# A change to a kernel

A Trainium2 kernel in Tile for eight cores. Each change is traced through the code before it is run; then its result is given, and at the end why.

## The kernel

This version passes the check below. Parts that the changes do not touch are left out, as marked.

~~~python
import concourse.bass as bass
import concourse.tile as tile
from concourse import mybir
from concourse.masks import make_identity
DT = mybir.dt
BF = DT.bfloat16
F32 = DT.float32
AF = mybir.ActivationFunctionType
ALU = mybir.AluOpType
AX = mybir.AxisListType
GROUPS = [list(range(8))]
NT = 2304
HS = 31
RT = 62
NTL = 38
NPAD = RT * NTL
NKP = 4
NQ = 5
PIECES = [(0, 2016), (2016, 2304)]
def input_shard_spec():
    ax = ("core_a", "core_b", "hbm")
    return {
        "L0_conv_mask": (ax, None, None),
        "L0_conv_Wq": (None, ax),
        "L0_conv_Wk": (None, ax),
        "L0_conv_bq": (ax,),
        "L0_conv_bk": (ax,),
        "L0_conv_Wv": (None, ax),
        "L0_conv_bv": (ax,),
        "L0_conv_dw_w": (None, None, None, ax),
        "L0_conv_dw_b": (ax,),
    }
def kernel(tc, ins, outs):
    nc = tc.nc
    pid = nc.partition_id()
    half = pid % 2
    bo = pid // 2
    x = ins["x"]
    xf = x[:, :, :, :].rearrange("b h w c -> (b h w) c")
    outf = outs[0][:, :, :, :].rearrange("b h w c -> (b h w) c")
    const = tc.sbuf_pool(name="const", bufs=1)
    cp = const.__enter__()
    dram = tc.tile_pool(name="dram", bufs=1, space=bass.MemoryType.DRAM)
    dp = dram.__enter__()
    def cct(shape, dtype, name):
        return cp.tile(shape, dtype, name=name)
    ident = cct([128, 128], BF, "ident")
    make_identity(nc, ident[:])
    identf = cct([128, 128], F32, "identf")
    nc.gpsimd.tensor_copy(identf[:], ident[:])
    ones = cct([128, 128], BF, "ones")
    nc.gpsimd.memset(ones[:], 1.0)
    onesf = cct([128, 128], F32, "onesf")
# ... lines 54 to 59 stand in the diff
    C = cct([128, NT], BF, "c")
    QX1 = cct([128, 2, NPAD], BF, "qx1")
    dm = cct([128, 2, 32], BF, "dm")
    Osb = cct([128, NPAD], BF, "osb")
    LPo = cct([128, NT], BF, "LPo")
    OT = cct([128, NT], BF, "OT")
    LT = cct([8, NT], BF, "LT")
    sendP = dp.tile([8, 16, NT], BF, name="sendP")
    sendO = [dp.tile([8, 16, n1 - n0], BF, name=f"sendO{j}") for j, (n0, n1) in enumerate(PIECES)]
    sendL = [dp.tile([8, n1 - n0], BF, name=f"sendL{j}") for j, (n0, n1) in enumerate(PIECES)]
    mask = ins["L0_conv_mask"]
    def load_kp(t):
        for h in range(2):
            m0 = t * RT + HS * h
            r = min(HS, NT - m0)
            if r > 0:
                for p in range(2):
# ... lines 77 to 104 stand in the diff
        def rot4(dst, src, eng):
            for s, f in ((0, 1.0), (1, 0.25)):
                eng.tensor_scalar_mul(dst[:, 0, s, :], src[:, s, :], f)
                d2 = dst[:, 1, s, :].rearrange("p (i two) -> p i two", two=2)
                s2 = src[:, s, :].rearrange("p (i two) -> p i two", two=2)
# ... lines 110 to 118 stand in the diff
        nc.vector.tensor_copy(BR[:, 3], brow[:, 3:4, :].to_broadcast([1, 8, 16]))
        bps = ps.tile([128, 4], F32, name="bps", tag="small")
        for k in range(4):
            nc.tensor.matmul(bps[:, k:k + 1], lhsT=BR[:, k].rearrange("p a b -> p (a b)"), rhs=ones[0:1, 0:1], start=True, stop=True)
# ... lines 123 to 159 stand in the diff
        ga = pp.tile([128, 2, 4], F32, name="ga")
        nc.vector.tensor_copy(ga[:].rearrange("p a b -> p (a b)"), gps[:])
        vr = pp.tile([128, 4], F32, name="vr")
# ... lines 163 to 261 stand in the diff
                    for s in range(2):
                        nc.sync.dma_start(out=sendP[2 * b + s, :, c * 1152:(c + 1) * 1152], in_=LPs[64 * c + 16 * b:64 * c + 16 * b + 16, :])
            with tc.collective(replica_groups=GROUPS, shared_outs=[LPo[:]], sems=1) as cc:
                (recv,) = cc.sems
                n = cc.remote_dma_broadcast_einops(LPo[:], sendP[:], remote_sem=recv, rearrange="R S c n -> S (R c) n")
                cc.wait_inc(recv, n, acquire=[LPo[:]])
        out.append(send)
        return out
    def exchange(j):
        n0, n1 = PIECES[j]
        for b in range(4):
            for s in range(2):
                nc.sync.dma_start(out=sendO[j][2 * b + s], in_=Osb[32 * b:32 * b + 16, n0:n1])
                nc.sync.dma_start(out=sendL[j][2 * b + s:2 * b + s + 1, :], in_=Osb[32 * b + 16:32 * b + 17, n0:n1])
        with tc.collective(replica_groups=GROUPS, shared_outs=[OT[:, n0:n1], LT[:, n0:n1]], sems=1) as cc:
            (recv,) = cc.sems
            n = cc.remote_dma_broadcast_einops(OT[:, n0:n1], sendO[j][:], remote_sem=recv, rearrange="R S c n -> S (R c) n")
            n += cc.remote_dma_broadcast_einops(LT[:, n0:n1], sendL[j][:], remote_sem=recv, rearrange="R S n -> S R n")
# ... lines 280 to 286 stand in the diff
        def build_q(t):
            nc.gpsimd.tensor_mul(Q[t % NQ][:], QX1[:, :, t * RT:t * RT + 32].unsqueeze(2).to_broadcast([128, 2, 2, 32]),
                                 dm[:].unsqueeze(1).to_broadcast([128, 2, 2, 32]))
        def s1_item(t, c):
            w = 512 if c < 4 else 256
            ns = nset(t)
            if c == 0:
                MX[t] = mp.tile([128, 2, 5], F32, name="mx")
            a = s1p.tile([128, 2, 512], F32, name="s1")
            for h in range(ns):
                for p in range(2):
                    nc.tensor.matmul(a[64 * p:64 * p + 64, h, 0:w], lhsT=Q[t % NQ][64 * h:64 * h + 64, p].rearrange("k b n -> k (b n)"),
                                     rhs=KP[t % NKP][64 * h:64 * h + 64, p, c * 512:c * 512 + w], start=True, stop=True)
            nc.vector.reduce_max(MX[t][:, 0:ns, c], a[:, 0:ns, 0:w], axis=AX.X)
            if c == 4:
                MR[t] = mp.tile([128, 2], BF, name="m2")
# ... lines 303 to 309 stand in the diff
            for h in range(ns):
                nc.sync.dma_start(out=Q[t % NQ][64 * h + 32:64 * h + 33].rearrange("o p b n -> o (p b n)"), in_=mr[h:h + 1, :])
        def st_item(t, k):
            ns = nset(t)
            if k == 0:
                P_[t] = ptp.tile([128, 2, 18, 4, 32], BF, name="P")
            nm = 4 if k < 4 else 2
            aa = [stp.tile([128, 4, 4, 32], F32, name="st") for _ in range(ns)]
            for j in range(nm):
                i = 4 * k + j
                for p in range(2):
                    for h in range(ns):
                        for u in range(2):
                            nc.tensor.matmul(aa[h][64 * u:64 * u + 64, j, 2 * p:2 * p + 2], lhsT=KP[t % NKP][64 * h:64 * h + 64, p, i * 128 + 64 * u:i * 128 + 64 * u + 64],
                                             rhs=Q[t % NQ][64 * h:64 * h + 64, p], start=True, stop=True)
            for h in range(ns):
# ... lines 326 to 363 stand in the diff
    def ct(shape, dtype, name):
        return lp_.tile(shape, dtype, name=name)
    XR = ct([128, 18, 128], F32, "xr")
    wo = ct([128, 128], BF, "wo")
    nc.gpsimd.dma_start(out=wo[:], in_=ins["L0_conv_Wo"][:, :])
    bor = ct([1, 128], BF, "bor")
    nc.gpsimd.dma_start(out=bor[:], in_=ins["L0_conv_bo"][:].unsqueeze(0))
    with tc.sbuf_pool(name="xrp", bufs=1) as pp, tc.psum_pool(name="xrps", bufs=2) as ps:
        xo = pp.tile([128, 18, 128], BF, name="xo")
        nc.gpsimd.dma_start(out=xo[:], in_=xf[bass.ds(bo * NT, NT), :].rearrange("(i p) c -> p i c", p=128))
        for g in range(6):
            pj = ps.tile([128, 3, 128], F32, name="pj4", tag="pj")
            for i in range(3):
                k = g * 3 + i
                nc.tensor.matmul(pj[:, i, :], lhsT=LPo[:, k * 128:(k + 1) * 128], rhs=wo[:], start=True, stop=False)
                nc.tensor.matmul(pj[:, i, :], lhsT=ones[0:1, :], rhs=bor[:], start=False, stop=False)
                nc.tensor.matmul(pj[:, i, :], lhsT=ident[:], rhs=xo[:, k, :], start=False, stop=True)
            nc.scalar.copy(XR[:, g * 3:(g + 1) * 3, :], pj[:])
    E8 = ct([8, 8, 16], BF, "E8")
    nc.gpsimd.tensor_copy(E8[:], ident[0:8, 0:8].unsqueeze(2).to_broadcast([8, 8, 16]))
    T = ct([128, 18, 128], F32, "T")
    tn = ct([128, 18, 128], BF, "tn")
    tnT = ct([128, NT], BF, "tnT")
    VB = ct([128, 18, 130], BF, "VB")
    QP = ct([128, 1152], BF, "QP")
    T2o = ct([128, 9, 128], F32, "T2o")
    def small_ln(pool, src, ntile, out_fn, eps, name):
        mvv = pool.tile([128, ntile, 2], F32, name=name + "mv")
        for i in range(ntile):
            stt = pool.tile([128, 6], F32, name=name + "st", tag=name + "st", bufs=4)
            nc.vector.bn_stats(stt[:], src[:, i, :])
            nc.vector.bn_aggr(mvv[:, i, :], stt[:])
        r = pool.tile([128, ntile], F32, name=name + "r")
        nc.scalar.activation(r[:], mvv[:, :, 1], AF.Ln, bias=eps[:])
        nc.scalar.activation(r[:], r[:], AF.Exp, scale=-0.5)
        nm = pool.tile([128, ntile], F32, name=name + "nm")
        nc.vector.tensor_mul(nm[:], mvv[:, :, 0], r[:])
        nc.vector.tensor_scalar_mul(nm[:], nm[:], -1.0)
        for i in range(ntile):
            out_fn(i, nm[:, i:i + 1], r[:, i:i + 1])
    with tc.sbuf_pool(name="p2", bufs=1) as pp, tc.psum_pool(name="p2ps", bufs=2) as ps:
        wqk = pp.tile([128, 3, 128], BF, name="wqk")
        nc.gpsimd.dma_start(out=wqk[:, 0, :], in_=ins["L1_attn_Wq"][:, :])
        nc.gpsimd.dma_start(out=wqk[:, 1, :], in_=ins["L1_attn_Wk"][:, :])
        nc.gpsimd.dma_start(out=wqk[:, 2, :], in_=ins["L1_attn_Wv"][:, :])
        brw = pp.tile([1, 2, 128], BF, name="brw")
        nc.gpsimd.dma_start(out=brw[:, 0, :], in_=ins["L1_attn_bq"][:].unsqueeze(0))
        nc.gpsimd.dma_start(out=brw[:, 1, :], in_=ins["L1_attn_bv"][:].unsqueeze(0))
        wT = pp.tile([128, 2, 128], BF, name="wT")
        tp = ps.tile([128, 2, 128], BF, name="tpw", tag="tp")
        for k in range(2):
            nc.tensor.transpose(tp[:, k, :], wqk[:, k, :], ident[:])
        nc.vector.tensor_copy(wT[:], tp[:])
        gp = ps.tile([128, 128], F32, name="gp", tag="mm")
        nc.tensor.matmul(gp[:], lhsT=wT[:, 0, :], rhs=wT[:, 1, :], start=True, stop=True)
        G = pp.tile([128, 128], BF, name="G")
        nc.vector.tensor_copy(G[:], gp[:])
        bq = pp.tile([128, 1], BF, name="bq")
        bp = ps.tile([128, 1], F32, name="bp", tag="mm")
        nc.tensor.matmul(bp[:], lhsT=brw[:, 0, :], rhs=ones[0:1, 0:1], start=True, stop=True)
        nc.vector.tensor_copy(bq[:], bp[:])
        bp2 = ps.tile([128, 1], F32, name="bp2", tag="mm")
        nc.tensor.matmul(bp2[:], lhsT=wT[:, 1, :], rhs=bq[:], start=True, stop=True)
        gcol = pp.tile([128, 1], F32, name="gcol")
        nc.vector.tensor_copy(gcol[:], bp2[:])
        bvp = ps.tile([128, 128], F32, name="bvp", tag="mm")
        nc.tensor.matmul(bvp[:], lhsT=ones[0:1, :], rhs=brw[:, 1, :], start=True, stop=True)
        bvb = pp.tile([128, 128], F32, name="bvb")
        nc.vector.tensor_copy(bvb[:], bvp[:])
        RL = pp.tile([8, NT], F32, name="RL")
        RB = pp.tile([8, NT], BF, name="RB")
        AT = pp.tile([128, NT], BF, name="AT")
        for g in range(6):
            sl = slice(g * 384, (g + 1) * 384)
            nc.scalar.activation(RL[:, sl], LT[:, sl], AF.Ln)
            nc.scalar.activation(RB[:, sl], RL[:, sl], AF.Exp, scale=-1.0)
            bc = ps.tile([128, 384], F32, name="bc", tag="mm")
            nc.tensor.matmul(bc[:], lhsT=E8[:].rearrange("p a b -> p (a b)"), rhs=RB[:, sl], start=True, stop=True)
            nc.vector.tensor_tensor(AT[:, sl], OT[:, sl], bc[:], ALU.mult)
            tt = ps.tile([128, 3, 128], F32, name="tt", tag="tt")
# ... lines 444 to 447 left out
        def ln1(i, nm, r):
            if i % 2 == 0:
                nc.scalar.activation(tn[:, i, :], T[:, i, :], AF.Identity, bias=nm, scale=r)
            else:
                nc.vector.tensor_scalar(tn[:, i, :], T[:, i, :], r, nm, ALU.mult, ALU.add)
        small_ln(pp, T, 18, ln1, eps5, "l1")
        for g in range(3):
            tp = ps.tile([128, 6, 128], BF, name="tp2", tag="tp")
            for i in range(6):
                nc.tensor.transpose(tp[:, i, :], tn[:, g * 6 + i, :], ident[:])
            nc.scalar.copy(tnT[:, g * 768:(g + 1) * 768], tp[:].rearrange("p a b -> p (a b)"))
        tnO = pp.tile([128, 1152], BF, name="tnO")
        nc.vector.tensor_copy(tnO[:], tnT[:, bass.ds(half * 1152, 1152)])
        for g in range(3):
            qp_ = ps.tile([128, 384], F32, name="qp", tag="mm")
# ... lines 463 to 465 left out
        for g in range(6):
            vp = ps.tile([128, 3, 128], F32, name="vp", tag="tt")
# ... lines 468 to 470 left out
            nc.scalar.copy(VB[:, g * 3:(g + 1) * 3, 0:128], vp[:])
        nc.gpsimd.tensor_add(T2o[:], T[:, bass.ds(half * 9, 9), :], bvb[:].unsqueeze(1).to_broadcast([128, 9, 128]))
    with tc.sbuf_pool(name="p3", bufs=2) as pp, tc.psum_pool(name="p3s1", bufs=2) as s1p, \
            tc.psum_pool(name="p3st", bufs=2) as stp, tc.psum_pool(name="p3pv", bufs=1) as pvp:
        for g in range(3):
            m = pp.tile([128, 3, 3], F32, name="m")
            for j in range(3):
                q = QP[:, (g * 3 + j) * 128:(g * 3 + j + 1) * 128]
                for c in range(2):
                    a = s1p.tile([128, 1024], F32, name="a")
                    for e in range(2):
                        c0 = c * 1024 + e * 512
                        nc.tensor.matmul(a[:, e * 512:(e + 1) * 512], lhsT=q, rhs=tnT[:, c0:c0 + 512], start=True, stop=True)
                    nc.vector.reduce_max(m[:, j, c:c + 1], a[:], axis=AX.X)
# ... lines 485 to 488 left out
            nc.vector.reduce_max(m[:, :, 2], a[:, 0:3, :], axis=AX.X)
            m2 = pp.tile([128, 3], F32, name="m2")
            nc.vector.reduce_max(m2[:], m[:], axis=AX.X)
            D = pp.tile([128, 3, 128], BF, name="D")
            for j in range(3):
                nc.vector.tensor_scalar(D[:, j, :], ident[:], m2[:, j:j + 1], -1.0, ALU.mult, ALU.mult)
            P = pp.tile([128, 18, 384], BF, name="P")
            pv = pvp.tile([128, 3, 130], F32, name="pv")
            for i in range(18):
                st = stp.tile([128, 384], F32, name="st")
                nc.tensor.matmul(st[:], lhsT=tnT[:, i * 128:(i + 1) * 128], rhs=QP[:, g * 384:(g + 1) * 384], start=True, stop=False)
                nc.tensor.matmul(st[:], lhsT=ones[:], rhs=D[:].rearrange("p a b -> p (a b)"), start=False, stop=True)
                nc.scalar.activation(P[:, i, :], st[:], AF.Exp)
                for j in range(3):
                    nc.tensor.matmul(pv[:, j, 0:129], lhsT=P[:, i, j * 128:(j + 1) * 128], rhs=VB[:, i, 0:129],
                                     start=(i == 0 and j == 0), stop=i == 17, skip_group_check=True)
            rl = pp.tile([128, 3, 1], F32, name="rl")
            nc.vector.reciprocal(rl[:], pv[:, :, 128:129])
            for j in range(3):
                nc.vector.scalar_tensor_tensor(T2o[:, g * 3 + j, :], pv[:, j, 0:128], rl[:, j, :], T2o[:, g * 3 + j, :], ALU.mult, ALU.add)
# ... lines 509 to 511 left out
    with tc.sbuf_pool(name="p4", bufs=1) as pp, tc.psum_pool(name="p4ps", bufs=2) as ps:
        W1 = pp.tile([128, 8, 256], BF, name="W1")
        nc.gpsimd.dma_start(out=W1[:], in_=ins["L1_ffn_W1"][:, :, :].rearrange("e d f -> d e f"))
        W2 = pp.tile([128, 8, 2, 128], BF, name="W2")
        nc.gpsimd.dma_start(out=W2[:], in_=ins["L1_ffn_W2"][:, :, :].rearrange("e (k p) d -> p e k d", p=128))
        b1r = pp.tile([16, 128], BF, name="b1r")
        nc.gpsimd.dma_start(out=b1r[:], in_=ins["L1_ffn_b1"][:, :].rearrange("e (k p) -> (e k) p", p=128))
        b2r = pp.tile([1, 8, 128], BF, name="b2r")
        nc.gpsimd.dma_start(out=b2r[:], in_=ins["L1_ffn_b2"][:, :].unsqueeze(0))
        gbr = pp.tile([1, 2, 128], BF, name="gbr")
        nc.gpsimd.dma_start(out=gbr[:, 0, :], in_=ins["L1_ffn_gamma"][:].unsqueeze(0))
        nc.gpsimd.dma_start(out=gbr[:, 1, :], in_=ins["L1_ffn_beta"][:].unsqueeze(0))
        wrb = pp.tile([128, 8], BF, name="wrb")
        nc.gpsimd.dma_start(out=wrb[:], in_=ins["L1_ffn_Wr"][:, :])
# ... lines 526 to 528 left out
        nc.gpsimd.dma_start(out=brb[:], in_=ins["L1_ffn_br"][:].unsqueeze(0))
        br = pp.tile([1, 8], F32, name="br")
        nc.gpsimd.tensor_copy(br[:], brb[:])
        b1p = ps.tile([128, 16], BF, name="b1p", tag="tp")
        nc.tensor.transpose(b1p[:], b1r[:], ident[0:16, 0:16])
        b1 = pp.tile([128, 8, 2], F32, name="b1")
        nc.vector.tensor_copy(b1[:].rearrange("p a b -> p (a b)"), b1p[:])
        gbp = ps.tile([128, 2, 128], F32, name="gbp", tag="mm")
# ... lines 537 to 540 left out
        def ln2(i, nm, r):
            if i % 2 == 0:
                nc.scalar.activation(u[:, i, :], T2o[:, i, :], AF.Identity, bias=nm, scale=r)
            else:
                nc.vector.tensor_scalar(u[:, i, :], T2o[:, i, :], r, nm, ALU.mult, ALU.add)
        small_ln(pp, T2o, 9, ln2, eps5, "l2")
        nc.vector.tensor_copy(ub[:], u[:])
        sp = ps.tile([128, 1], F32, name="sp", tag="mm")
# ... lines 549 to 557 left out
        for g in range(3):
            tp = ps.tile([128, 3, 128], BF, name="tp3", tag="tp")
            for i in range(3):
                nc.tensor.transpose(tp[:, i, :], ub[:, g * 3 + i, :], ident[:])
            nc.vector.tensor_copy(uT[:, g * 384:(g + 1) * 384], tp[:].rearrange("p a b -> p (a b)"))
        nc.gpsimd.tensor_add(T2o[:], T2o[:], gb[:, 1:2, :].to_broadcast([128, 9, 128]))
# ... lines 564 to 566 left out
        nc.vector.tensor_scalar_mul(m5[:, 0:4], m5[:, 0:4], 1.0 / NT)
        nc.vector.tensor_copy(m5[:, 4:5], m5[:, bass.ds(bo, 1)])
        lp = ps.tile([5, 8], F32, name="lp", tag="mm")
        nc.tensor.matmul(lp[:], lhsT=m5[:], rhs=wr[:], start=True, stop=False)
        nc.tensor.matmul(lp[:], lhsT=onesf[0:1, 0:5], rhs=br[:], start=False, stop=True)
        def softmax(src, np_, w, name, scale=None):
            mxx = pp.tile([np_, 1], F32, name=name + "m")
            nc.vector.reduce_max(mxx[:], src, axis=AX.X)
# ... lines 575 to 577 left out
            nc.scalar.activation(e[:], src, AF.Exp, bias=mxx[:], accum_out=s[:])
# ... lines 579 to 584 left out
        nc.vector.tensor_scalar(sel[:, 1:2], identf[0:5, 4:5], -float(NT), float(NT), ALU.mult, ALU.add)
        rp = ps.tile([1, 2, 8], F32, name="rp", tag="mm")
# ... lines 587 to 592 left out
        nc.vector.tensor_scalar(sc[:], sc[:], 1440.0, 1.0, ALU.mult, ALU.min)
# ... lines 594 to 599 left out
        wp = ps.tile([128, 2], F32, name="wp", tag="mm")
# ... lines 601 to 616 left out
        for g in range(3):
            for f in range(4):
                hp = ps.tile([128, 384], F32, name="hp", tag="hp")
                nc.tensor.matmul(hp[:], lhsT=W1s[:, f // 2, (f % 2) * 128:(f % 2 + 1) * 128], rhs=uT[:, g * 384:(g + 1) * 384], start=True, stop=True)
                nc.scalar.activation(HT[:, f, g * 384:(g + 1) * 384], hp[:], AF.Gelu, bias=b1s[:, f // 2, f % 2:f % 2 + 1])
        R = pp.tile([128, 9, 128], F32, name="R")
        for g in range(3):
            yp = ps.tile([128, 3, 128], F32, name="yp", tag="mm")
# ... lines 625 to 631 left out
        def ln3(i, nm, r):
            nc.vector.tensor_scalar(Z[:, i, :], R[:, i, :], r, nm, ALU.mult, ALU.add)
        small_ln(pp, R, 9, ln3, eps5, "l3")
        mine = pp.tile([128, 9, 128], BF, name="mine")
        nc.vector.tensor_mul(Z[:], Z[:], gb[:, 0:1, :].to_broadcast([128, 9, 128]))
# ... lines 637 to 642 left out
        for r in range(8):
            eng = nc.sync if r % 2 == 0 else nc.scalar
            eng.dma_start(out=outf[r * 1152:(r + 1) * 1152, :].rearrange("(i p) c -> p i c", p=128),
# ... lines 646 to 649 left out
~~~

## The check

Each version is built for the chip and then run in the instruction-level simulator with its race detector on. The run must end, and the outputs must be finite and agree with the reference within bounds. A version can fail by a data race, a semaphore race, a deadlock, NaN or inf, wrong values, a read of memory that it has not written, or a refusal by the build. The simulator fills memory that was never written with NaN and refuses most reads of bytes that still belong to an earlier tile. Tile gives a tile its slot at its first write; tiles of one tag take their slots in the order in which the code first writes them, while other ready work may be reordered; a deadlock over slots is found when the kernel is built.

## Change 1, to the kernel above

~~~diff
--- before.py
+++ after.py
@@ -54,6 +54,8 @@
     nc.gpsimd.memset(onesf[:], 1.0)
     eps5 = cct([128, 1], F32, "eps5")
     nc.gpsimd.memset(eps5[:], 1e-5)
+    mhalf = cct([128, 18], F32, "mhalf")
+    nc.gpsimd.memset(mhalf[:], -0.5)
     KP = [cct([128, 2, NT], BF, f"kp{j}") for j in range(NKP)]
     Q = [cct([128, 2, 2, 32], BF, f"q{j}") for j in range(NQ)]
     VA = cct([128, 18, 4, 32], BF, "va")
@@ -77,28 +79,63 @@
                     nc.sync.dma_start(out=KP[t % NKP][64 * h + 33:64 * h + 33 + r, p, :], in_=mask[0, m0:m0 + r, :])
     pro = tc.sbuf_pool(name="pro", bufs=1)
     pp = pro.__enter__()
-    with tc.sbuf_pool(name="pro2", bufs=2) as pp2, tc.psum_pool(name="props", bufs=2) as ps:
+    with tc.sbuf_pool(name="pro2", bufs=2) as pp2, tc.psum_pool(name="props", bufs=1) as ps:
         xt = [pp2.tile([128, 18, 128], BF, name=f"xt{b}", bufs=1) for b in range(4)]
-        qs = [nc.sync, nc.scalar, nc.sync, nc.scalar]
-        for b in range(4):
-            qs[b].dma_start(out=xt[b][:], in_=xf[b * NT:(b + 1) * NT, :].rearrange("(p i) c -> p i c", i=18))
         sc2 = pp2.tile([128, 2, 18, 16], BF, name="sc2", bufs=1)
-        for k, nm in enumerate(("L0_conv_cos", "L0_conv_sin")):
-            nc.gpsimd.dma_start(out=sc2[:, k], in_=ins[nm][:, :, :].rearrange("h w d -> (h w) d").rearrange("(p i) d -> p i d", i=18))
         wsm = pp.tile([128, 2, 16], BF, name="wsm")
+        brow = pp.tile([1, 4, 16], BF, name="brow")
+        wvh = pp.tile([128, 16], BF, name="wvh")
+        dww = pp.tile([25, 16], BF, name="dww")
+        def load_x(b, eng):
+            eng.dma_start(out=xt[b][:], in_=xf[b * NT:(b + 1) * NT, :].rearrange("(p i) c -> p i c", i=18))
+        load_x(0, nc.sync)
+        load_x(1, nc.scalar)
         nc.scalar.dma_start(out=wsm[:, 0, :], in_=ins["L0_conv_Wq"][:, :])
         nc.scalar.dma_start(out=wsm[:, 1, :], in_=ins["L0_conv_Wk"][:, :])
-        brow = pp.tile([1, 4, 16], BF, name="brow")
+        for k, nm in enumerate(("L0_conv_cos", "L0_conv_sin")):
+            nc.sync.dma_start(out=sc2[:, k], in_=ins[nm][:, :, :].rearrange("h w d -> (h w) d").rearrange("(p i) d -> p i d", i=18))
+        load_x(2, nc.sync)
         for k, nm in enumerate(("L0_conv_bq", "L0_conv_bk", "L0_conv_bv", "L0_conv_dw_b")):
             nc.scalar.dma_start(out=brow[:, k, :], in_=ins[nm][:].unsqueeze(0))
-        wvh = pp.tile([128, 16], BF, name="wvh")
         nc.scalar.dma_start(out=wvh[:], in_=ins["L0_conv_Wv"][:, :])
-        dww = pp.tile([25, 16], BF, name="dww")
         nc.scalar.dma_start(out=dww[:], in_=ins["L0_conv_dw_w"][:, :, :, :].rearrange("a b o c -> (a b o) c"))
+        load_x(3, nc.scalar)
+        ONE2 = 1.0 + 16256 / 2 ** 23
+        NEG2 = -ONE2
+        def fill(eng, ap, v):
+            eng.memset(ap, {0.0: 0.0, ONE2: 1.0, NEG2: -1.0}[v])
         WB = pp.tile([128, 2, 4, 2, 4, 16], BF, name="WB")
-        nc.gpsimd.memset(WB[:], 0.0)
+        fill(nc.vector, WB[:].rearrange("p a b c d e -> p (a b c d e)"), 0.0)
+        fill(nc.vector, KP[0][:].rearrange("p a b -> p (a b)"), NEG2)
+        fill(nc.vector, QX1[:].rearrange("p a b -> p (a b)"), ONE2)
+        for h in range(2):
+            nc.vector.memset(QX1[64 * h:64 * h + 32, :, NT - HS:], 0.0)
+        gm = pp.tile([128, 128], F32, name="gm")
+        nc.gpsimd.memset(gm[:], 0.25)
+        gmv = gm[:].rearrange("p (g f) -> p g f", f=4)
+        nc.gpsimd.affine_select(out=gmv, in_=gmv, compare_op=ALU.is_ge, fill=0.0, base=0,
+                                pattern=[[-4, 32], [0, 4]], channel_multiplier=1)
+        nc.gpsimd.affine_select(out=gmv, in_=gmv, compare_op=ALU.is_ge, fill=0.0, base=3,
+                                pattern=[[4, 32], [0, 4]], channel_multiplier=-1)
+        nc.gpsimd.memset(dm[:], 0.0)
+        dsum = pp.tile([128, 2], F32, name="dsum")
+        for h in range(2):
+            r = slice(64 * h, 64 * h + 32)
+            nc.vector.reduce_sum(dsum[r, :], ident[r, r].rearrange("p (b d) -> p b d", d=16), axis=AX.X)
+            nc.gpsimd.tensor_copy(dm[r, :, 0:HS], dsum[r, :].unsqueeze(2).to_broadcast([32, 2, HS]))
+            nc.gpsimd.tensor_copy(dm[64 * h + 32:64 * h + 64, :, 0:HS], ident[64 * h + 32:64 * h + 64, 64 * h + 33:64 * h + 64].unsqueeze(1).to_broadcast([32, 2, HS]))
+        for j in range(1, NKP):
+            fill(nc.gpsimd, KP[j][:].rearrange("p a b -> p (a b)"), NEG2)
+        fill(nc.gpsimd, VA[:].rearrange("p a b c -> p (a b c)"), 0.0)
+        nc.gpsimd.memset(VA[:, :, :, 16:17], 1.0)
         WVP = pp.tile([128, 4, 2, 4, 16], BF, name="WVP")
-        nc.gpsimd.memset(WVP[:], 0.0)
+        fill(nc.gpsimd, WVP[:].rearrange("p a b c d -> p (a b c d)"), 0.0)
+        VP = pp.tile([128, 53, 52], BF, name="VP")
+        fill(nc.gpsimd, VP[:].rearrange("p a b -> p (a b)"), 0.0)
+        for b in range(4):
+            nc.gpsimd.tensor_copy(WVP[:, b, :, b, :], wvh[:].unsqueeze(1).to_broadcast([128, 2, 16]))
+        dw8 = pp.tile([25, 8, 16], BF, name="dw8")
+        nc.gpsimd.tensor_copy(dw8[:], dww[:].unsqueeze(1).to_broadcast([25, 8, 16]))
         wr4 = pp.tile([128, 2, 2, 16], BF, name="wr4")
         BR = pp.tile([1, 4, 8, 16], BF, name="BR")
         br4 = pp.tile([1, 2, 2, 16], BF, name="br4")
@@ -110,9 +147,34 @@
                 eng.tensor_scalar_mul(d2[:, :, 0], s2[:, :, 1], -f)
                 eng.tensor_scalar_mul(d2[:, :, 1], s2[:, :, 0], f)
         rot4(wr4, wsm, nc.vector)
-        rot4(br4, brow, nc.vector)
         for b in range(4):
             nc.vector.tensor_copy(WB[:, :, b, :, b, :], wr4[:])
+        mv = pp.tile([128, 4, 2], F32, name="mv")
+        xT = [pp2.tile([128, 128, 18], BF, name=f"xT{b}", bufs=1) for b in range(4)]
+        CS = [pp2.tile([128, 128, 18], BF, name=f"CS{k}", bufs=1) for k in range(2)]
+        def batch_in(b):
+            st = pp2.tile([128, 6, 6], F32, name="st")
+            for g in range(3):
+                tp = ps.tile([128, 6, 128], BF, name="tp", tag="tp", bufs=4)
+                for i in range(6):
+                    nc.tensor.transpose(tp[:, i, :], xt[b][:, g * 6 + i, :], ident[:])
+                for s in range(2):
+                    nc.vector.bn_stats(st[:, g * 2 + s, :], tp[:, s * 3:(s + 1) * 3, :].rearrange("c i p -> c (i p)"))
+                nc.scalar.copy(xT[b][:, :, g * 6:(g + 1) * 6], tp[:].rearrange("c i p -> c p i"))
+            nc.vector.bn_aggr(mv[:, b, :], st[:].rearrange("p a b -> p (a b)"))
+        def tables(k):
+            sc8 = pp2.tile([128, 18, 8, 16], BF, name="sc8", bufs=1)
+            nc.vector.tensor_copy(sc8[:], sc2[:, k].unsqueeze(2).to_broadcast([128, 18, 8, 16]))
+            for g in range(3):
+                tp = ps.tile([128, 6, 128], BF, name="tp", tag="tp", bufs=4)
+                for i in range(6):
+                    nc.tensor.transpose(tp[:, i, :], sc8[:, g * 6 + i].rearrange("p a d -> p (a d)"), ident[:])
+                nc.scalar.copy(CS[k][:, :, g * 6:(g + 1) * 6], tp[:].rearrange("c i p -> c p i"))
+        batch_in(0)
+        tables(0)
+        batch_in(1)
+        tables(1)
+        rot4(br4, brow, nc.vector)
         for r in range(2):
             nc.vector.tensor_copy(BR[:, r].rearrange("p (s b) d -> p s b d", s=2), br4[:, r].unsqueeze(2).to_broadcast([1, 2, 4, 16]))
         nc.vector.tensor_copy(BR[:, 2], brow[:, 2:3, :].to_broadcast([1, 8, 16]))
@@ -123,37 +185,11 @@
         bcol = pp.tile([128, 5], F32, name="bcol")
         nc.vector.tensor_copy(bcol[:, 0:4], bps[:])
         nc.vector.tensor_add(bcol[:, 4:5], bcol[:, 2:3], bcol[:, 3:4])
-        CS = [pp2.tile([128, 128, 18], BF, name=f"CS{k}", bufs=1) for k in range(2)]
-        for k in range(2):
-            sc8 = pp2.tile([128, 18, 8, 16], BF, name="sc8")
-            nc.vector.tensor_copy(sc8[:], sc2[:, k].unsqueeze(2).to_broadcast([128, 18, 8, 16]))
-            for g in range(3):
-                tp = ps.tile([128, 6, 128], BF, name="tp", tag="tp")
-                for i in range(6):
-                    nc.tensor.transpose(tp[:, i, :], sc8[:, g * 6 + i].rearrange("p a d -> p (a d)"), ident[:])
-                nc.scalar.copy(CS[k][:, :, g * 6:(g + 1) * 6], tp[:].rearrange("c i p -> c p i"))
-        mv = pp.tile([128, 4, 2], F32, name="mv")
-        xT = [pp2.tile([128, 128, 18], BF, name=f"xT{b}", bufs=1) for b in range(4)]
-        for b in range(4):
-            st = pp2.tile([128, 6, 6], F32, name="st")
-            for g in range(3):
-                tp = ps.tile([128, 6, 128], BF, name="tp", tag="tp")
-                for i in range(6):
-                    nc.tensor.transpose(tp[:, i, :], xt[b][:, g * 6 + i, :], ident[:])
-                nc.scalar.copy(xT[b][:, :, g * 6:(g + 1) * 6], tp[:].rearrange("c i p -> c p i"))
-                for s in range(2):
-                    nc.vector.bn_stats(st[:, g * 2 + s, :], tp[:, s * 3:(s + 1) * 3, :].rearrange("c i p -> c (i p)"))
-            nc.vector.bn_aggr(mv[:, b, :], st[:].rearrange("p a b -> p (a b)"))
-        gm = pp.tile([128, 128], F32, name="gm")
-        nc.gpsimd.memset(gm[:], 0.25)
-        gmv = gm[:].rearrange("p (g f) -> p g f", f=4)
-        nc.gpsimd.affine_select(out=gmv, in_=gmv, compare_op=ALU.is_ge, fill=0.0, base=0,
-                                pattern=[[-4, 32], [0, 4]], channel_multiplier=1)
-        nc.gpsimd.affine_select(out=gmv, in_=gmv, compare_op=ALU.is_ge, fill=0.0, base=3,
-                                pattern=[[4, 32], [0, 4]], channel_multiplier=-1)
+        batch_in(2)
+        batch_in(3)
         me = pp.tile([128, 2, 4], F32, name="me")
+        nc.vector.tensor_mul(me[:, 1, :], mv[:, :, 0], mv[:, :, 0])
         nc.vector.tensor_copy(me[:, 0, :], mv[:, :, 0])
-        nc.vector.tensor_mul(me[:, 1, :], mv[:, :, 0], mv[:, :, 0])
         nc.vector.tensor_add(me[:, 1, :], me[:, 1, :], mv[:, :, 1])
         gps = ps.tile([128, 8], F32, name="gps", tag="small")
         nc.tensor.matmul(gps[:], lhsT=gm[:], rhs=me[:].rearrange("p a b -> p (a b)"), start=True, stop=True)
@@ -163,99 +199,88 @@
         nc.vector.tensor_mul(vr[:], ga[:, 0, :], ga[:, 0, :])
         nc.vector.tensor_sub(vr[:], ga[:, 1, :], vr[:])
         rs = pp.tile([128, 4], F32, name="rs")
-        nc.scalar.activation(rs[:], vr[:], AF.Ln, bias=eps5[:])
-        nc.scalar.activation(rs[:], rs[:], AF.Exp, scale=-0.5)
+        nc.vector.tensor_scalar_add(vr[:], vr[:], 1e-5)
+        nc.gpsimd.tensor_tensor(rs[:], vr[:], mhalf[:, 0:4], ALU.pow)
         nmr = pp.tile([128, 4], F32, name="nmr")
-        nc.vector.tensor_mul(nmr[:], ga[:, 0, :], rs[:])
-        nc.vector.tensor_scalar_mul(nmr[:], nmr[:], -1.0)
+        nc.vector.scalar_tensor_tensor(nmr[:], ga[:, 0, :], -1.0, rs[:], ALU.mult, ALU.mult)
         xn = pp.tile([128, 4, NT], BF, name="xn")
-        for b in range(4):
-            nc.vector.tensor_scalar(xn[:, b, :], xT[b][:].rearrange("c p i -> c (p i)"), rs[:, b:b + 1], nmr[:, b:b + 1], ALU.mult, ALU.add)
-        nc.gpsimd.memset(QX1[:, :, NT - HS:], 0.0)
-        for h in range(2):
-            nc.gpsimd.memset(QX1[64 * h + 32:64 * h + 64, :, :], 1.0)
+        for b in (3, 0, 1, 2):
+            xs = xT[b][:].rearrange("c p i -> c (p i)")
+            if b == 3:
+                nc.scalar.activation(xn[:, b, :], xs, AF.Identity, bias=nmr[:, b:b + 1], scale=rs[:, b:b + 1])
+            else:
+                nc.vector.tensor_scalar(xn[:, b, :], xs, rs[:, b:b + 1], nmr[:, b:b + 1], ALU.mult, ALU.add)
+        def spread(a, b, js):
+            for h in range(2):
+                for p in range(2):
+                    for j in js:
+                        nc.sync.dma_start(out=KP[j][64 * h:64 * h + 32, p, a:b], in_=C[64 + 32 * p:96 + 32 * p, a:b])
+        def spread_q(a, b):
+            for h in range(2):
+                e = min(b, NT - HS * h)
+                for p in range(2):
+                    nc.scalar.dma_start(out=QX1[64 * h:64 * h + 32, p, a:e], in_=C[32 * p:32 * p + 32, a + HS * h:e + HS * h])
+        load_kp(0)
         chunks = [(c * 512, min(512, NT - c * 512)) for c in range(5)]
         for c0, cw in chunks:
             ab = []
             for r in range(2):
-                pj = ps.tile([128, 512], F32, name=f"pj{r}", tag=f"pj{r}", bufs=1)
+                pj = ps.tile([128, 512], F32, name=f"pj{r}", tag=f"pj{r}")
                 for b in range(4):
                     nc.tensor.matmul(pj[:, 0:cw], lhsT=WB[:, r, b].rearrange("p a b d -> p (a b d)"), rhs=xn[:, b, c0:c0 + cw],
                                      start=b == 0, stop=b == 3)
                 t = pp2.tile([128, 512], F32, name=f"ab{r}")
                 nc.vector.scalar_tensor_tensor(t[:, 0:cw], pj[:, 0:cw], bcol[:, r:r + 1], CS[r][:].rearrange("c p i -> c (p i)")[:, c0:c0 + cw], ALU.add, ALU.mult)
                 ab.append(t)
-            nc.vector.tensor_add(C[:, c0:c0 + cw], ab[0][:, 0:cw], ab[1][:, 0:cw])
-        for p in range(2):
-            for h in range(2):
-                nc.scalar.dma_start(out=QX1[64 * h:64 * h + 32, p, 0:NT - HS * h], in_=C[32 * p:32 * p + 32, HS * h:NT])
-        for j in range(NKP):
-            for p in range(2):
-                for h in range(2):
-                    nc.sync.dma_start(out=KP[j][64 * h:64 * h + 32, p, :], in_=C[64 + 32 * p:96 + 32 * p, :])
-        for j in range(NKP):
-            for h in range(2):
-                nc.gpsimd.memset(KP[j][64 * h + 32:64 * h + 33], -1.0)
+            eng = nc.vector if c0 == 2048 else nc.gpsimd
+            eng.tensor_add(C[:, c0:c0 + cw], ab[0][:, 0:cw], ab[1][:, 0:cw])
+            if c0 == 1024:
+                spread(0, 1536, [0])
+                spread_q(0, 1500)
+        spread(1536, NT, [0])
+        spread_q(1500, NT)
+        for j in range(1, NKP):
             load_kp(j)
-        nc.gpsimd.memset(dm[:], 0.0)
-        dsum = pp.tile([128, 2], F32, name="dsum")
-        for h in range(2):
-            r = slice(64 * h, 64 * h + 32)
-            nc.vector.reduce_sum(dsum[r, :], ident[r, r].rearrange("p (b d) -> p b d", d=16), axis=AX.X)
-            nc.gpsimd.tensor_copy(dm[r, :, 0:HS], dsum[r, :].unsqueeze(2).to_broadcast([32, 2, HS]))
-            nc.gpsimd.tensor_copy(dm[64 * h + 32:64 * h + 64, :, 0:HS], ident[64 * h + 32:64 * h + 64, 64 * h + 33:64 * h + 64].unsqueeze(1).to_broadcast([32, 2, HS]))
-        nc.gpsimd.memset(VA[:], 0.0)
-        nc.gpsimd.memset(VA[:, :, :, 16:17], 1.0)
+            spread(0, NT, [j])
         for b in range(4):
-            pv = ps.tile([128, 18, 16], F32, name="pvv", tag="tp")
+            pv = ps.tile([128, 18, 16], F32, name="pvv", tag="tp", bufs=4)
             for i in range(18):
                 nc.tensor.matmul(pv[:, i, :], lhsT=xn[:, b, i * 128:(i + 1) * 128], rhs=wvh[:], start=True, stop=True)
             nc.scalar.copy(VA[:, :, b, 0:16], pv[:])
-        for b in range(4):
-            nc.gpsimd.tensor_copy(WVP[:, b, :, b, :], wvh[:].unsqueeze(1).to_broadcast([128, 2, 16]))
-        dw8 = pp.tile([25, 8, 16], BF, name="dw8")
-        nc.gpsimd.tensor_copy(dw8[:], dww[:].unsqueeze(1).to_broadcast([25, 8, 16]))
         wps = ps.tile([128, 32], BF, name="wps", tag="small")
         nc.tensor.transpose(wps[:, 0:25], dw8[:].rearrange("p a d -> p (a d)"), ident[0:25, 0:25])
         dwT = pp.tile([128, 6, 5], F32, name="dwT")
         nc.gpsimd.memset(dwT[:, 5, :], 0.0)
         nc.vector.tensor_copy(dwT[:, 0:5, :].rearrange("p a b -> p (a b)"), wps[:, 0:25])
         DG = pp.tile([128, 3, 5, 64], BF, name="DG")
+        LPs = pp.tile([128, 1152], BF, name="LPs")
+    def build_dg():
         for s in range(2):
             r = slice(64 * s, 64 * s + 64)
             for j in range(3):
                 nc.gpsimd.tensor_mul(DG[r, j], ident[r, 64 * s:64 * s + 64].unsqueeze(1).to_broadcast([64, 5, 64]),
                                      dwT[r, 2 * j + s, :].unsqueeze(2).to_broadcast([64, 5, 64]))
-        VP = pp.tile([128, 53, 52], BF, name="VP")
-        nc.gpsimd.memset(VP[:], 0.0)
-        LPs = pp.tile([128, 1152], BF, name="LPs")
-    def lepe_items(stp):
+    def lepe_items(pool):
         out = []
         for c in range(6):
-            box = []
-            def vproj(b, c=c, box=box):
-                if b == 0:
-                    box.append(stp.tile([128, 8, 48], F32, name="lv", tag="st"))
-                pj = box[0]
-                nc.tensor.matmul(pj[:].rearrange("p a b -> p (a b)"), lhsT=WVP[:, b].rearrange("p a b d -> p (a b d)"),
-                                 rhs=xn[:, b, c * 384:(c + 1) * 384], start=b == 0, stop=b == 3)
-                if b == 3:
-                    nc.scalar.activation(VP[0:64, 2 + c * 8:10 + c * 8, 2:50], pj[0:64], AF.Identity, bias=bcol[0:64, 2:3])
-                    nc.scalar.activation(VP[64:128, 1 + c * 8:9 + c * 8, 2:50], pj[64:128], AF.Identity, bias=bcol[64:128, 2:3])
-            out += [lambda b=b, f=vproj: f(b) for b in range(4)]
-        for q in range(3):
-            box = []
-            def conv(k, q=q, box=box):
-                if k == 0:
-                    box.append(stp.tile([128, 8, 48], F32, name="lc", tag="st"))
-                pj = box[0]
-                j, kx = divmod(k, 5)
-                for c in range(2):
-                    y0 = 24 * c + 8 * q + 2 * j
-                    nc.tensor.matmul(pj[64 * c:64 * c + 64], lhsT=DG[:, j, kx, :], rhs=VP[:, y0:y0 + 8, kx:kx + 48], start=k == 0, stop=k == 14)
-                if k == 14:
-                    nc.scalar.activation(LPs[:, q * 384:(q + 1) * 384], pj[:].rearrange("p a b -> p (a b)"), AF.Identity, bias=bcol[:, 4:5])
-            out += [lambda k=k, f=conv: f(k) for k in range(15)]
+            def vproj(c=c):
+                pj = pool.tile([128, 8, 48], F32, name="lv", tag="aux")
+                for b in range(4):
+                    nc.tensor.matmul(pj[:].rearrange("p a b -> p (a b)"), lhsT=WVP[:, b].rearrange("p a b d -> p (a b d)"),
+                                     rhs=xn[:, b, c * 384:(c + 1) * 384], start=b == 0, stop=b == 3)
+                nc.scalar.activation(VP[0:64, 2 + c * 8:10 + c * 8, 2:50], pj[0:64], AF.Identity, bias=bcol[0:64, 2:3])
+                nc.scalar.activation(VP[64:128, 1 + c * 8:9 + c * 8, 2:50], pj[64:128], AF.Identity, bias=bcol[64:128, 2:3])
+            out.append(vproj)
+        for q in range(12):
+            def conv(q=q):
+                pj = pool.tile([128, 2, 48], F32, name="lc", tag="aux")
+                for k in range(15):
+                    j, kx = divmod(k, 5)
+                    for c in range(2):
+                        y0 = 24 * c + 2 * q + 2 * j
+                        nc.tensor.matmul(pj[64 * c:64 * c + 64], lhsT=DG[:, j, kx, :], rhs=VP[:, y0:y0 + 2, kx:kx + 48], start=k == 0, stop=k == 14)
+                nc.scalar.activation(LPs[:, q * 96:(q + 1) * 96], pj[:].rearrange("p a b -> p (a b)"), AF.Identity, bias=bcol[:, 4:5])
+            out.append(conv)
         def send():
             for c in range(2):
                 for b in range(4):
@@ -280,7 +305,7 @@
             cc.wait_inc(recv, n, acquire=[OT[:, n0:n1], LT[:, n0:n1]])
     with tc.sbuf_pool(name="pt", bufs=2) as ptp, tc.sbuf_pool(name="mxp", bufs=4) as mp, \
             tc.psum_pool(name="s1", bufs=2) as s1p, tc.psum_pool(name="stp", bufs=3) as stp, \
-            tc.psum_pool(name="pvp", bufs=1) as pvp:
+            tc.psum_pool(name="auxp", bufs=1) as auxp:
         MX, MR, P_, PV_ = {}, {}, {}, {}
         def nset(t):
             return 2 if t * RT + HS < NT else 1
@@ -303,7 +328,7 @@
                 nc.vector.reduce_max(MR[t][:, 0:ns], MX[t][:, 0:ns], axis=AX.X)
         def tr_item(t):
             ns = nset(t)
-            tr = stp.tile([2, 128], F32, name="tr", tag="st")
+            tr = auxp.tile([2, 128], F32, name="tr", tag="aux")
             nc.tensor.matmul(tr[0:ns], lhsT=MR[t][:, 0:ns], rhs=ident[:], start=True, stop=True)
             mr = mp.tile([2, 128], BF, name="mr")
             nc.scalar.copy(mr[0:ns], tr[0:ns])
@@ -326,38 +351,40 @@
                 nc.scalar.activation(P_[t][:, h, 4 * k:4 * k + nm], aa[h][:, 0:nm], AF.Exp)
             if k == 4 and t + NKP < NTL:
                 load_kp(t + NKP)
-        def pv_item(t):
+        def pv_item(t, part):
             ns = nset(t)
-            pv = pvp.tile([128, 2, 32], F32, name="pv")
-            for i in range(18):
+            if part == 0:
+                PV_[t] = auxp.tile([128, 2, 32], F32, name="pv", tag="aux")
+            pv = PV_[t]
+            for i in range(9 * part, 9 * part + 9):
                 for b in range(4):
                     nc.tensor.matmul(pv[32 * b:32 * b + 32, 0:ns], lhsT=VA[:, i, b, :], rhs=P_[t][:, 0:ns, i, b, :], start=i == 0, stop=i == 17)
-            nc.scalar.copy(Osb[:, t * RT:t * RT + HS * ns].rearrange("p (s n) -> p s n", s=ns), pv[:, 0:ns, 0:HS])
-            if t in PIECE_AT:
-                exchange(PIECE_AT[t])
+            if part == 1:
+                nc.scalar.copy(Osb[:, t * RT:t * RT + HS * ns].rearrange("p (s n) -> p s n", s=ns), pv[:, 0:ns, 0:HS])
+                if t in PIECE_AT:
+                    exchange(PIECE_AT[t])
         PIECE_AT = {-(-n1 // RT) - 1: j for j, (n0, n1) in enumerate(PIECES)}
         LAG = 2
         build_q(0)
         build_q(1)
-        lep = lepe_items(stp)
+        build_q(2)
+        build_dg()
+        lep = lepe_items(auxp)
         with tc.manual_schedule(engines={mybir.EngineType.PE}):
             for t in range(NTL + LAG + 1):
-                if t + 2 < NTL:
+                if 0 < t and t + 2 < NTL:
                     build_q(t + 2)
                 for c in range(5):
                     if t < NTL:
                         s1_item(t, c)
                     if LAG <= t < NTL + LAG:
                         st_item(t - LAG, c)
-                    if c == 1:
-                        if t >= LAG + 1:
-                            pv_item(t - LAG - 1)
-                        if 1 <= t <= NTL:
-                            tr_item(t - 1)
-                        if t >= 3:
-                            for _ in range(4):
-                                if lep:
-                                    lep.pop(0)()
+                    if c == 0 and t >= 3 and lep:
+                        lep.pop(0)()
+                    if c == 1 and 1 <= t <= NTL:
+                        tr_item(t - 1)
+                    if c in (2, 3) and t >= LAG + 1:
+                        pv_item(t - LAG - 1, c - 2)
     pro.__exit__(None, None, None)
     late = tc.sbuf_pool(name="late", bufs=1)
     lp_ = late.__enter__()
~~~

### Trace

1. Hunks in order.
 - Constants: new `mhalf` [128,18] F32.
 - Prologue: `props` goes to bufs=1. Loads are reordered, with cos/sin moved from gpsimd to sync. A `fill` helper sets WB, KP, QX1, VA, WVP and VP. `gm`, `dm`, `WVP` and `dw8` move earlier.
 - `batch_in`/`tables`: tag "tp" at bufs=4, `sc8` at bufs=1.
 - Statistics: `rs` by gpsimd pow, `nmr` in one instruction, xn[3] on scalar.
 - Projection: adds into C mostly on gpsimd, `spread`/`spread_q` DMAs in column pieces.
 - DG is built in `build_dg`. The LePE items become 6 `vproj`, 12 `conv` and one send.
 - PSUM pool `pvp` becomes `auxp`, whose tag "aux" is shared by lv, lc, tr and pv.
 - `pv_item` is split into two parts, and build_q(2) is hoisted.

2. PSUM in the prologue. "tp" holds [128,6,128] BF = 1536 B, one bank, four slots; `pvv` is 18*16*4 = 1152 B in the same tag. "small" takes one bank, pj0 and pj1 one each (512*4 = 2048 B). The sum is 7 of 8. In the main loop s1 is 2*512*4 = 4096 B, two banks by two slots = 4; st is 4*4*32*4 = 2048 B by three = 3; aux is one. That is 8 exactly: `lv` needs 8*48*4 = 1536 B, `lc` 384 B, pv 256 B, tr 512 B, each one padded bank.

3. SBUF. `mhalf` adds 72 B, and `sc8` drops one buffer of 18*8*16*2 = 4608 B. The other moved tiles belonged to `pp` or `pp2` already, so growth in the prologue is negative.

4. Does `fill` write odd values? `{0.0: 0.0, ONE2: 1.0, NEG2: -1.0}[v]` maps the three keys used to 0, 1 and -1, written through bf16 views. WB has six dims against "p a b c d e", WVP five against "p a b c d", VA four, VP three. The letters match.

5. KP contents. KP was given -1 at rows 64h+32 only; now the whole tile is -1 first. load_kp writes rows 33..63 of each half for t = 0..3 (r = 31 there), and spread writes rows 0..31. Row 32 keeps -1 as required. For KP[0] the vector fill precedes load_kp(0) and spread in program order, so Tile draws the write-after-write waits. For j = 1..3 the gpsimd fill precedes both DMAs.

6. QX1. All ones, then rows 64h..64h+31, columns 2273..2355, go to zero. spread_q(0,1500) runs after the chunk c0=1024, when C covers 0..1535: h=0 reads C 0..1499, h=1 reads C 31..1530. spread_q(1500,2304): h=0 writes 1500..2303; h=1 has e = 2273 and reads C 1531..2303. No gap, no read of C before its add. The last build_q, t=37, reads 2294..2325: data and zeros in half 0, zeros in half 1, ones in the mask rows. spread(0,1536) and spread(1536,2304) likewise cover KP[0].

7. Normalisation. vr becomes var + 1e-5, then `nc.gpsimd.tensor_tensor(rs[:], vr[:], mhalf[:, 0:4], ALU.pow)`: three SBUF operands, F32, [128,4], no PSUM. `mhalf` is memset beforehand. The power -0.5 of a positive number is the former Ln/Exp result. Whether this engine's tensor_tensor takes pow the Trainium skill does not say; nothing printed denies it. `nmr` is mean * -1 * rs, the same value. xn[3] as Identity with scale=rs and bias=nmr has the same form as ln1.

8. DMA casts. The Trainium skill's DMA page ties a cast to GpSimd-issued DMAs. cos and sin now go on sync into BF `sc2`. Would that cast? x, Wq and the mask already go into BF tiles on sync/scalar, so those inputs are bf16. `brb` is followed by a tensor_copy to F32, which suggests that the gpsimd queue is not chosen for casting. The dtype of cos/sin is not printed, so a small doubt remains.

9. Slot order in the prologue. batch_in(0) writes three tp tiles; tables(0), batch_in(1) and tables(1) follow, each released by its scalar copy and, for batches, bn_stats. No reader waits on a later tile. The second `sc8` write waits for the transposes of the first. "small" goes bps, gps, wps; bps is evacuated to bcol before gps is asked for. ACT and DVE both read a tp bank: the skill calls such simultaneous reads a collision, and Tile serialises a same-bank pair within a tensor, which is the case here.

10. The chunk loop. The gpsimd adds read F32 `ab` from SBUF and write BF C; only c0=2048 goes to vector. `ab0`/`ab1` have two slots, so the third chunk's write waits for the first add. No cycle.

11. Can the single aux slot deadlock under the fixed PE order? At t=3: c=0 vproj (four matmuls, two activations release it); c=1 tr_item(2), released by the scalar copy to mr; c=2 pv_item(0,0) opens pv with 9*4 matmuls; c=3 finishes it and copies out. Between c=2 and c=3 come only the s1 and st items of c=3, in other pools. At t=20 the item is conv number 11, and the pattern is the same. At t=40 only pv_item(37) remains. No aux tile is opened while another is pending on later PE work.

12. Accumulation across the split: start at i==0 in part 0, stop at i==17 in part 1. The four b write separate 32-partition quadrants, and nothing else touches the bank meanwhile, so the written-bits stay valid. In conv, c=0 and c=1 are separate halves, also distinct quadrants.

13. Conv indices. y0 = 24c + 2q + 2j, two rows; maximum 24+22+4 = 50, rows 50..51 of 53. LPs pieces q*96 for 12 items cover 1152. The old 8-row form at row 8q+r equals the new q' = 4q + r/2. All six vproj precede the convs in program order, and the VP border zeros come from the fill. There are 19 items from t=3, so send falls at t=21, before exchange at t=35 and t=40.

14. P has two slots. At t, P[t-2] is written and P[t-3] read at c=2,3; P[t-1] first needs the slot at t+1, c=0. Q: build_q(2) is before the loop, and `0 < t` skips its duplicate. build_q(t+2) takes the slot of t-3, whose st_item ran at t-1. DG is written by build_dg ahead of the first conv, from dwT written earlier.

15. Weighing. The riskiest new access is the single aux bank, shared by four users, with pv held open across two items; it closes because every other aux user sits at c=0 or c=1. The column-piece DMAs from C close by the chunk bounds. What is left is builder acceptance of pow on gpsimd and the cos/sin dtype, neither shown to fail. The forecast is a pass.

Verdict before the run: it passes the check (chance of passing: 84 in 100).

### Result

The version passed the check.

## Why change 1 passed

A near version produced NaN or inf:

~~~text
concourse.bass_interp.WorkerFailure: Worker process crashed during simulation: 1 (exit code 1), 2 (exit code 1), 3 (exit code 1), 4 (exit code 1), 5 (exit code 1), 6 (exit code 1), 7 (exit code 1), 8 (exit code 1)
Worker 1 raised bass_rust.NonfiniteError: dt.float32@st_763_set:[[512, 128], [1, 512]]_acted has 31744 nonfinite elements, 48.4375%
(The other workers' errors are in this exception's `raised`, and on stderr.)
~~~

From that version to this one:

~~~diff
--- before.py
+++ after.py
@@ -101,7 +101,8 @@
         nc.scalar.dma_start(out=dww[:], in_=ins["L0_conv_dw_w"][:, :, :, :].rearrange("a b o c -> (a b o) c"))
         load_x(3, nc.scalar)
-        ONE2, NEG2 = 1.001956939697265625, -1.001956939697265625
+        ONE2 = 1.0 + 16256 / 2 ** 23
+        NEG2 = -ONE2
         def fill(eng, ap, v):
-            eng.memset(ap.bitcast(F32), v)
+            eng.memset(ap, {0.0: 0.0, ONE2: 1.0, NEG2: -1.0}[v])
         WB = pp.tile([128, 2, 4, 2, 4, 16], BF, name="WB")
         fill(nc.vector, WB[:].rearrange("p a b c d e -> p (a b c d e)"), 0.0)
~~~

The place that could most easily have broken is `fill`, because row 64h+32 of KP must hold -1: Q's row there receives the score maximum, so the product subtracts it before `AF.Exp`. Step 5 states this for KP.

This version writes `{0.0: 0.0, ONE2: 1.0, NEG2: -1.0}[v]` straight into the bf16 view.

The near version wrote `v` through `ap.bitcast(F32)`. Its 1.001956939697265625 is 1 + 16416/2^23, word 0x3F804020, so a pair of bf16 holds 2.5 and 1.0. The negative is 0xBF804020: the pair +2.5 and -1.0. Half the keys then got +2.5 times the maximum added. The pair +1, +1 needs 1 + 16256/2^23, which is ONE2 here; through the bitcast its negative would be 0xBF803F80, the pair +1 and -1, while -1, -1 is 0xBF80BF80. Dropping the bitcast, not the new constant, mends the sign.

The message fits: 31744 of 128·512 = 65536 elements is 48.4375%, that is 1/2 · 31/32. One half is every other key; 31 of 32 is `HS` columns, as `dm[..., 0:HS]` leaves column 31 zero, so its maximum is 0. The exponential's overflow is the likely source; the message names tile and count, not the line.

The deciding rule is the code's own sign convention plus the bf16 bit layout; no skill page is needed.

The trace in hindsight. Step 4 decided it: it asked "Does `fill` write odd values?" and read the mapping to 0, 1 and -1; step 5 followed the -1 to row 64h+32. Step 15 instead called the aux bank the riskiest access.



Step 7 left open whether gpsimd's `tensor_tensor` takes `ALU.pow`; the pass settles that for the build and simulator. Step 8 guessed the dtype of cos/sin, and leaned on `brb`, whose declaration is left out; the pass shows the sync-queue loads are accepted. Neither settles anything about the chip.

To carry over. When a memset fills narrow elements through a wider bitcast, decode both halves of the word, sign included, and follow each to its reader; here only one half carried the minus sign that the softmax shift needed.
